# A change to a kernel

A Trainium2 kernel in raw Bass. Each change is traced through the code before it is run; then its result is given, and at the end why.

## The kernel

This version passes the check below. Parts that the changes do not touch are left out, as marked.

~~~python
from contextlib import ExitStack
import numpy as np
import concourse.bass as bass
from concourse import mybir
ALU = mybir.AluOpType
ACT = mybir.ActivationFunctionType
AX = mybir.AxisListType
F32 = mybir.dt.float32
I32 = mybir.dt.int32
F32R = mybir.dt.float32r
BF16 = mybir.dt.bfloat16
U16 = mybir.dt.uint16
P = 128
D = 128
DE = 64
WIN = 64
EPS = 1e-5
NG = 4
GT = 4
TILES = NG * GT
LAG = 2
CLOSE = 3
BR = 128
HI, LO, SOME, EACH = 0, 32, 64, 96
PICKED = (1, 3)
PIECES = 3
SPAN = 5
# ... lines 28 to 32 left out
def gnn_kernel(nc, x, xT, src_pt, dst_pt, dst_flat, base_tab, open_tab, efT,
               W1, b1, W2T, b2, Wg, bg, Wt, bt, gamma, beta, out):
    N = out.shape[0]
    NP = x.shape[0]
    NB, NT, ITERS = shapes(N, dst_pt.shape[1] * P)
    FINAL = ITERS - 1
    assert NP == NB * P and D == P
    NBASE = base_tab.shape[1]
    ROWS_LAST = N - (NB - 1) * P
    SUMS = 2
    LAST = NB - 1
# ... lines 44 to 46 left out
    NQ = len(PICKED)
    PC = GT - 1
    HALF = NB // 2
    with ExitStack() as ctx:
        def sb(name, shape, dt=F32):
            return ctx.enter_context(nc.sbuf_tensor(name, shape, dt))
        def ps(name, shape):
            return ctx.enter_context(nc.psum_tensor(name, shape, F32))
        def sem(name):
            return ctx.enter_context(nc.semaphore(name))
# ... lines 57 to 60 left out
        x_all = sb("x_all", [P, NB, D])
# ... lines 62 to 70 left out
        vec_parts = sb("vec_parts", [1, PIECES, 4 * D], BF16)
# ... lines 72 to 80 left out
        ident = sb("ident", [P, P])
# ... lines 82 to 85 left out
        base_f = sb("base_f", [P, NBASE])
        base_col = sb("base_col", [P, NBASE])
        slack = sb("slack", [P, NBASE])
        rel = sb("rel", [P, NT])
        dst_f = sb("dst_f", [P, NT])
        red = sb("red", [P, 4])
        bad = sb("bad", [P, 4])
        flag = sb("flag", [1, 1], I32)
        aggcnt = sb("aggcnt", [P, 2, NP])
        pst = sb("pst", [P, 2, NB, D])
        idx = sb("idx", [P, NG, GT], I32)
        lhs = sb("lhs", [P, NG, GT * P])
# ... lines 98 to 103 stand in the diff
        onehot = sb("onehot", [P, NG, GT, WIN])
        h = sb("h", [P, NG, GT, D])
        parts = sb("parts", [P, PIECES, NB, D], BF16)
        rest = xT_all[:, :].rearrange("p (b f) -> p b f", f=D)
        node_ids = sb("node_ids", [P, NB, P], U16)
        node_p = sb("node_p", [P, 1])
        src_f = sb("src_f", [P, NQ, ITERS])
        src16 = sb("src16", [ITERS, NQ * P], U16)
        srcb = [sb(f"srcb{q}", [P, P], U16) for q in range(NQ)]
        pick = [sb(f"pick{q}", [P, NB, P], BF16) for q in range(NQ)]
        xT_blk = [sb(f"xT_blk{s}", [P, P]) for s in range(NS)]
        ablk = [sb(f"ablk{s}", [P, P]) for s in range(NS)]
# ... lines 116 to 146 left out
        pre = [ps(f"pre{j}", [P, GT * D]) for j in range(NG)]
        pagg = [ps(f"pagg{r}", [P, 512]) for r in range(SUMS)]
        pnx = ps("pnx", [P, 512])
        pna = ps("pna", [P, 512])
        pflag = pagg[1]
# ... lines 152 to 155 left out
        banks = pre + pagg[0:1]
        XCH = 4
        NCH = -(-NB // XCH)
# ... lines 159 to 190 left out
        src16_out = sem("src16_out")
        srcb_in = [sem(f"srcb_in{q}") for q in range(NQ)]
        part_ready = [sem(f"part_ready{k}") for k in range(PIECES)]
        rest_ready = sem("rest_ready")
        pick_ready = [sem(f"pick_ready{q}") for q in range(NQ)]
        turn_done = sem("turn_done")
        rowsT_ready = sem("rowsT_ready")
        away_ready = sem("away_ready")
        ohT_ready = sem("ohT_ready")
        cnt_half = sem("cnt_half")
        cnt_kept = sem("cnt_kept")
        vec_split = sem("vec_split")
# ... lines 203 to 213 stand in the diff
        ablk_ready = sem("ablk_ready")
        node_x_mm = sem("node_x_mm")
        node_mm = sem("node_mm")
        xg_ready = sem("xg_ready")
        gt_ready = sem("gt_ready")
        th_ready = sem("th_ready")
        upd_ready = sem("upd_ready")
        chain = [sem(f"chain{s}") for s in range(NS)]
        cblk_ready = sem("cblk_ready")
        out_ready = sem("out_ready")
        out_done = sem("out_done")
        g_idx_half = sem("g_idx_half")
# ... lines 226 to 237 left out
        def first(b):
            return isinstance(b, int) and b == 0
        def in_turn(b):
            return (b, 0, b)
# ... lines 242 to 244 left out
        def near(i, j, d):
            up, jj = divmod(j + d, NG)
            ii = i + up if up else i
            if isinstance(ii, int) and not 0 <= ii < ITERS:
                return None
            return ii, jj
        def out_buffer(b):
            return oblk_end[b - (LAST + 1 - OWN)] if isinstance(b, int) and b > LAST - OWN else oblk
        def closed(i, back=0):
            b = i - (LAG + back)
            return None if isinstance(b, int) and b < 0 else b
        def run_iterations(eng, body, between={}):
# ... lines 257 to 260 left out
            with eng.Fori(LAG + 3, FINAL) as i:
                body(i)
            body(FINAL)
        def gathers(j):
            return GT - 1 if j in PICKED else GT
        def gathered(i, j):
            return 16 * GT + i * (16 * gathers(j))
        def load_edges(eng, i, j):
            e0 = (i * TILES + j * GT) * P
            eng.dma_start(dstb[DE:P, j, :],
                          dst_flat[0:1, bass.ds(e0, GT * P)].to_broadcast([WIN, GT * P])).then_inc(edges_in[j], 16)
            eng.dma_start(lhs[0:DE, j, :], efT[:, bass.ds(e0, GT * P)]).then_inc(edges_in[j], 16)
        def load_base(eng, i, j):
            return eng.value_load(base_i[0:1, bass.ds(i * NG + j, 1)], min_val=0, max_val=N)
        def out_store(eng, b):
            eng.wait_ge(out_ready, b + 1)
            if isinstance(b, int) and b == LAST:
# ... lines 278 to 280 left out
        def loop_blocks(eng, stage):
            stage(0)
            with eng.Fori(1, NB - 1) as b:
                stage(b)
            stage(NB - 1)
        @block.sync
        def _(sp):
            sp.dma_start(w1s[:, :], W1[0:D, :]).then_inc(w1s_in, 16)
            for c in range(NCH):
                lo, hi = c * XCH * P, min((c + 1) * XCH, NB) * P
                sp.dma_start(xT_all[:, lo:hi], xT[:, lo:hi]).then_inc(xT_in[c], 16)
            sp.dma_start(w1d[:, :], W1[D:2 * D, :]).then_inc(w1d_in, 16)
            sp.dma_start(b1_bc[:, :], b1.to_broadcast([P, D])).then_inc(b1_in, 16)
            sp.dma_start(win[0:DE, :, :], W1[2 * D:2 * D + DE, :].rearrange("k (a n) -> k a n", a=1)
                         .to_broadcast([DE, NG, D])).then_inc(win_in, 16)
            for t, (table, ready, sent) in enumerate(((psrc_d, psrc_sb, psrc_out), (pdst_d, pdst_sb, pdst_out))):
                for c0, c1 in STORES:
                    lo, hi = c0 * XCH, min(c1 * XCH, NB)
                    sp.wait_ge(ready, c1)
                    sp.dma_start(table.rearrange("(b p) f -> p b f", p=P)[:, lo:hi, :],
                                 pst[:, t, lo:hi, :]).then_inc(sent, 16)
            sp.wait_ge(src16_ready, 1)
            sp.dma_start(src16_d, src16[:, :]).then_inc(src16_out, 16)
            def load_sources(i, j):
                q = PICKED.index(j)
                if not (isinstance(i, int) and i == 1):
                    take_waits(sp)
                    sp.wait_ge(pick_ready[q], i - 1)
                sp.dma_start(srcb[q][:, :],
                             src16_d[bass.ds(i, 1), q * P:(q + 1) * P].to_broadcast([P, P])).then_inc(srcb_in[q], 16)
            def block_load(b, s=0):
                if not first(b) and s == 0:
                    sp.wait_ge(node_x_mm, b)
                sent = blk_in[s]
                sp.dma_start(xT_blk[s][:, :], xT[:, bass.ds(b * P, P)]).then_inc(sent, 16)
                sp.dma_start(x_all[:, bass.ds(b, 1), :].rearrange("p a f -> p (a f)"),
                             x[bass.ds(b * P, P), :]).then_inc(sent, 16)
# ... lines 318 to 324 stand in the diff
                    if not first(i):
                        load_edges(sp, i, j)
                    if first(i) and j == 0:
                        sp.wait_ge(pdst_out, 16 * len(STORES))
                    sp.dma_start(win[DE:P, j, :], pdst_d[bass.ds(base, WIN), :]).then_inc(window_in[j], 16)
                    if j == 1 and closed(i, 1) is not None:
                        block_load(closed(i, 1))
            sp.wait_ge(win_in, 16)
            sp.wait_ge(src16_out, 16)
            sp.wait_ge(flag_ready, 1)
            bad_v = sp.value_load(flag[0:1, 0:1], min_val=0, max_val=3 * P)
            with sp.If(bad_v == 0):
                run_iterations(sp, body)
                block_load(LAST - 1)
                block_load(LAST, LAST_S)
                for b in range(LAST - 3, LAST + 1):
                    out_store(sp, b)
            with sp.Else():
                def load_tile(t):
                    if not isinstance(t, int):
                        sp.wait_ge(g_pre, t)
                    sp.dma_start(sef[:, :], efT[:, bass.ds(t * P, P)]).then_inc(g_ef, 16)
                load_tile(0)
                with sp.Fori(1, NT) as t:
                    load_tile(t)
                loop_blocks(sp, block_load)
            sp.wait_ge(out_done, 16 * NB)
        @block.gpsimd
        def _(pool):
            nc.gpsimd.iota(iota_i[:, :], pattern=[[1, P]], base=0, channel_multiplier=0).then_inc(iota_ready, 1)
            nc.gpsimd.iota(node_i[:, :], pattern=[[0, 1]], base=WIN, channel_multiplier=-1).then_inc(iota_ready, 1)
            pool.wait_ge(src_in, 16)
            for j in range(NG):
                for c in range(GT):
                    nc.gpsimd.indirect_dma_start(
                        out=gath[:, j, c, :], out_offset=None, in_=x,
                        in_offset=bass.IndirectOffsetOnAxis(ap=src_i[:, j * GT + c:j * GT + c + 1], axis=0)
# ... lines 362 to 364 left out
            def body(i):
                if first(i):
                    return
                for j in range(NG):
                    if isinstance(i, int) and i == 1:
# ... lines 370 to 382 left out
            with pool.Else():
                pool.wait_ge(pdst_out, 16 * len(STORES))
                def gather_tile(t):
                    pool.wait_ge(g_idx, t + 1)
                    if not isinstance(t, int):
# ... lines 388 to 397 left out
        def _(act):
# ... lines 399 to 405 left out
            nc.scalar.activation(idx[:, :, :], src_i[:, TILES:2 * TILES].rearrange("p (j c) -> p j c", c=GT),
                                 ACT.Copy).then_inc(idx_ready, 1)
            for j in range(NG):
                load_edges(act, 0, j)
            nc.scalar.activation(aggcnt[:, 0, :].rearrange("p (b f) -> p b f", f=P),
                                 ones[:, :].rearrange("p (a f) -> p a f", a=1).to_broadcast([P, NB, P]),
                                 ACT.Copy, scale=0.0).then_inc(zero_ready, 1)
# ... lines 413 to 420 left out
            def halve():
                act.wait_ge(wgt_in, 16 * 8)
                for w in (wx[:, 0:D], wa[:, 0:D], vec[0:1, 2 * D:3 * D]):
                    nc.scalar.activation(w, w, ACT.Copy, scale=0.5).then_inc(half, 1)
            def keep_fold():
                act.wait_ge(fold_mm, 1)
                nc.scalar.activation(w2a[:, :], pfold[:, 0:2 * D], ACT.Copy).then_inc(fold_ready, 1)
                nc.scalar.activation(vec[0:1, 0:2 * D], pfold[0:1, 2 * D:4 * D], ACT.Copy).then_inc(fold_ready, 1)
            def place_bias():
                act.wait_ge(vec_split, 4)
                act.wait_ge(vec_zero, 2)
                for row, lo in ((SOME, 0), (EACH, 2 * D)):
                    act.dma_start(biasw[row:row + PIECES, 0:2 * D],
                                  vec_parts[0:1, :, lo:lo + 2 * D]).then_inc(bias_in, 16)
            act.wait_ge(flag_ready, 1)
            bad_v = act.value_load(flag[0:1, 0:1], min_val=0, max_val=3 * P)
            def stage_copy(b, s, m):
                if not first(m):
                    act.wait_ge(node_mm, b)
                nc.scalar.activation(ablk[s][:, :], aggcnt[:, 0, bass.ds(b * P, P)], ACT.Copy).then_inc(ablk_ready, 1)
            def stage_xg(b, s, m):
                act.wait_ge(node_x_mm, b + 1)
                if not first(m):
                    act.wait_ge(gt_ready, b)
                nc.scalar.activation(xg[s][:, :], px[s][:, 0:2 * D], ACT.Copy).then_inc(xg_ready, 1)
            def stage_tanh(b, s, m):
                act.wait_ge(gt_ready, b + 1)
                if not first(m):
                    act.wait_ge(upd_ready, b)
                nc.scalar.activation(th[s][:, :], gt[s][:, :], ACT.Tanh).then_inc(th_ready, 1)
            def onehot_T(i, j):
                act.wait_ge(edges_in[j], i * 32 + 32)
                nc.scalar.activation(lhs[DE:P, j, :], dstb[DE:P, j, :], ACT.Abs,
                                     bias=base_col[DE:P, bass.ds(i * NG + j, 1)]).then_inc(away_ready, 1)
                act.wait_ge(away_ready, i * NG + (j + 1))
                nc.scalar.activation(lhs[DE:P, j, :], lhs[DE:P, j, :], ACT.Relu, bias=1.0,
                                     scale=-1.0, accum_out=cnt_win[DE:P, j:j + 1]).then_inc(ohT_ready, 1)
            def next_idx(i, j):
# ... lines 459 to 467 stand in the diff
                nc.scalar.activation(h[:, j, :, :], pre[j][:, :].rearrange("p (c f) -> p c f", f=D),
                                     ACT.Silu).then_inc(h_ready, 1)
                act.wait_ge(ohT_ready, i * NG + (j + 1))
                nc.scalar.activation(cnt_use[DE:P, j, 0:1], cnt_win[DE:P, j:j + 1], ACT.Copy).then_inc(cnt_half, 1)
                act.wait_ge(cnt_half, i * NG + (j + 1))
                nc.scalar.activation(cnt_use[DE:P, j, 1:2], cnt_use[DE:P, j, 0:1], ACT.Identity,
                                     bias=cnt_win[DE:P, j:j + 1], scale=-1.0).then_inc(cnt_kept, 1)
            def body(i):
# ... lines 476 to 481 stand in the diff
                        stage_xg(*in_turn(closed(i)))
# ... lines 483 to 495 stand in the diff
                        stage_tanh(*in_turn(closed(i, 1)))
                    if j == 1 and closed(i, 3) is not None:
                        out_store(act, closed(i, 3))
                    if isinstance(i, int) and i == 2 and j == 1:
                        place_bias()
            with act.If(bad_v == 0):
                act.wait_ge(psrc_sb, NCH)
                nc.scalar.activation(parts[:, 0, :, :], pst[:, 0, :, :], ACT.Copy).then_inc(part_ready[0], 1)
                for j in range(NG):
                    onehot_T(0, j)
                load_weights()
                act.wait_ge(rest_ready, 1)
# ... lines 508 to 513 stand in the diff
                stage_tanh(*ENDING)
            with act.Else():
                load_weights()
                halve()
                keep_fold()
                place_bias()
                def idx_tile(t):
                    if not isinstance(t, int):
                        act.wait_ge(g_gath, 32 * t)
                    nc.scalar.activation(sidx[:, 0:1], src_i[:, bass.ds(t, 1)], ACT.Copy).then_inc(g_idx_half, 1)
                    nc.scalar.activation(sidx[:, 1:2], dst_i[:, bass.ds(t, 1)], ACT.Copy).then_inc(g_idx, 1)
                    act.wait_ge(g_sum, t + 1)
                    if not isinstance(t, int):
                        act.wait_ge(g_mm, t * NB)
# ... lines 528 to 531 left out
                act.wait_ge(g_added, NT * NB)
                def stage(b):
                    stage_copy(*in_turn(b))
                    stage_xg(*in_turn(b))
                    stage_tanh(*in_turn(b))
# ... lines 537 to 539 left out
        def _(pe):
            n = 0
            for w, w_in in ((w1s, w1s_in), (w1d, w1d_in)):
                pe.wait_ge(w_in, 16)
                for c in range(NCH):
                    lo, hi = c * XCH, min((c + 1) * XCH, NB)
                    if w is w1s:
# ... lines 547 to 550 left out
                    for b in range(lo, hi):
                        mm = nc.tensor.matmul(banks[n % len(banks)][:, (b - lo) * D:(b - lo + 1) * D],
                                              lhsT=xT_all[:, b * P:(b + 1) * P], rhs=w[:, :], start=True, stop=True)
                    mm.then_inc(tab_mm, 1)
                    n += 1
                if w is w1s:
# ... lines 557 to 559 left out
                    for q in range(NQ):
                        nc.tensor.matmul(pflag[0:ITERS, (1 + q) * P:(2 + q) * P], lhsT=src_f[:, q, :], rhs=ident[:, :],
# ... lines 562 to 571 left out
            def node_x(b, s, m):
                pe.wait_ge(blk_in[s], m * 32 + 32)
                if not first(m):
                    pe.wait_ge(gt_ready, b)
                nc.tensor.matmul(px[s][:, 0:2 * D], lhsT=xT_blk[s][:, :], rhs=wx[:, :], start=True, stop=False)
            def node_bias(b, s, m):
                if isinstance(b, int):
# ... lines 579 to 583 left out
            def node_agg(b, s, m):
                if isinstance(b, int):
                    pe.wait_ge(fold_ready, 2)
                pe.wait_ge(ablk_ready, b + 1)
                if not first(m):
                    pe.wait_ge(gt_ready, b)
                nc.tensor.matmul(pa[s][:, 0:2 * D], lhsT=ablk[s][:, :], rhs=w2a[:, :],
                                 start=True, stop=True).then_inc(node_mm, 1)
            def pre_products(i, j):
                pe.wait_ge(window_in[j], i * 16 + 16)
                pe.wait_ge(ohT_ready, i * NG + (j + 1))
                if not first(i):
                    pe.wait_ge(h_ready, i * NG + (j + 1 - NG))
# ... lines 597 to 610 stand in the diff
                        mm = nc.tensor.matmul(pre[j][:, PC * D:(PC + 1) * D], lhsT=pick[PICKED.index(j)][:, b, :],
                                              rhs=parts[:, k, b, :], start=False,
                                              stop=(b == NB - 1 and k == PIECES - 1))
                return mm
            def turn_rows(j):
                pe.wait_ge(gath_in[j], 16 * GT)
                if j >= len(turned):
                    pe.wait_ge(rowsT_ready, j + 1 - len(turned))
                for c in range(GT):
                    mm = nc.tensor.matmul(turned[j % len(turned)][:, c * P:(c + 1) * P], lhsT=gath[:, j, c, :],
                                          rhs=ident[:, :], start=True, stop=True)
                mm.then_inc(turn_done, 1)
            def first_rows(j):
                pe.wait_ge(rowsT_ready, j + 1)
                for c in range(GT):
                    nc.tensor.matmul(pre[j][:, c * D:(c + 1) * D], lhsT=h[:, j, c, :], rhs=w1s[:, :],
                                     start=(c == 0), stop=False)
            def first_products(j):
                pe.wait_ge(window_in[j], 16)
                pe.wait_ge(ohT_ready, j + 1)
# ... lines 631 to 666 stand in the diff
                        pe.wait_ge(pdst_sb, NCH)
                    if j > 0:
                        first_rows(j - 1)
                first_rows(NG - 1)
                for j in range(NG):
                    first_products(j)
                run_iterations(pe, body, {1: fold})
# ... lines 674 to 679 stand in the diff
                pe.wait_ge(pdst_sb, NCH)
                fold()
                def sum_tile(t):
                    pe.wait_ge(g_ef, t * 16 + 16)
                    if not isinstance(t, int):
                        pe.wait_ge(g_sum, t)
                    nc.tensor.matmul(pre[0][:, 0:D], lhsT=sef[:, :], rhs=win[0:DE, 0, :],
                                     start=True, stop=True).then_inc(g_pre, 1)
                    pe.wait_ge(g_h, t + 1)
                    take_waits(pe)
                    with pe.Fori(0, NB) as b:
                        pe.wait_ge(g_oh, t * NB + b + 1)
                        nc.tensor.matmul(pagg[0][:, 0:P], lhsT=sh[:, :], rhs=soh[:, :], start=True, stop=True)
                        nc.tensor.matmul(pagg[0][:, P:2 * P], lhsT=ones[:, :], rhs=soh[:, :],
# ... lines 694 to 697 left out
                def stage(b):
                    node_x(*in_turn(b))
                    node_bias(*in_turn(b))
                    node_agg(*in_turn(b))
                loop_blocks(pe, stage)
        @block.vector
        def _(dve):
# ... lines 705 to 711 left out
            nc.vector.tensor_copy(node_f[:, :], node_i[:, :]).then_inc(prep, 1)
            done(3)
            nc.vector.tensor_scalar(node_p[:, :], node_f[:, :], -1.0, float(WIN), ALU.mult, ALU.add).then_inc(prep, 1)
            nc.vector.tensor_scalar(ident[:, :], iota_f[:, :], node_f[:, 0:1], float(WIN), ALU.add,
                                    ALU.is_equal).then_inc(prep, 1)
            dve.wait_ge(src_in, 16)
            for q in range(NQ):
                nc.vector.tensor_copy(src_f[:, q, :], src_i[:, :].rearrange("p (i t) -> p i t", t=TILES)
                                      [:, :, PICKED[q] * GT + PC]).then_inc(srcf_ready, 1)
            done(4)
            nc.vector.tensor_scalar(node_ids[:, :, :], iota_f[:, 0:NB].rearrange("p (b a) -> p b a", a=1)
                                    .to_broadcast([P, NB, P]), float(P), node_p[:, 0:1], ALU.mult,
# ... lines 724 to 729 stand in the diff
            done(10)
            for row in (HI, LO):
                nc.vector.memset(biasw[row:row + 1, 2 * D:2 * D + 1], 1.0).then_inc(vec_zero, 1)
            for s in range(NS):
                nc.vector.memset(cblk[s][EACH:EACH + PIECES, :], 1.0).then_inc(prep, 1)
            dve.wait_ge(tab_in, 48)
            nc.vector.tensor_copy(base_f[:, :], base_i[:, :]).then_inc(prep, 1)
            nc.vector.tensor_copy(dst_f[:, :], dst_i[:, :]).then_inc(prep, 1)
            done(14)
            nc.vector.tensor_scalar(base_col[:, :], base_f[:, :], -1.0, node_f[:, 0:1], ALU.mult,
                                    ALU.add).then_inc(prep, 1)
            nc.vector.tensor_tensor(slack[:, :], base_f[:, :], open_i[:, :], ALU.subtract).then_inc(prep, 1)
            nc.vector.tensor_tensor(rel[:, :].rearrange("p (g t) -> p g t", t=GT),
                                    dst_f[:, :].rearrange("p (g t) -> p g t", t=GT),
                                    base_f[:, :].rearrange("p (g a) -> p g a", a=1).to_broadcast([P, NBASE, GT]),
# ... lines 745 to 750 left out
            nc.vector.tensor_scalar(bad[:, 0:1], red[:, 0:1], float(WIN), None, ALU.is_ge).then_inc(prep, 1)
            nc.vector.tensor_scalar(bad[:, 1:3], red[:, 1:3], 0.0, None, ALU.is_lt).then_inc(prep, 1)
            done(22)
            nc.vector.tensor_reduce(bad[:, 3:4], bad[:, 0:3], AX.X, ALU.add).then_inc(bad_ready, 1)
            for n in range(2 * NCH):
# ... lines 756 to 760 left out
                lo, hi = n % NCH * XCH, min((n % NCH + 1) * XCH, NB)
                bk = banks[n % len(banks)][:, 0:(hi - lo) * D].rearrange("p (b f) -> p b f", f=D)
                dve.wait_ge(tab_mm, n + 1)
                if n < NCH:
                    nc.vector.tensor_copy(pst[:, 0, lo:hi, :], bk).then_inc(psrc_sb, 1)
                else:
                    b1v = b1_bc[:, :].rearrange("p (a f) -> p a f", a=1).to_broadcast([P, hi - lo, D])
                    nc.vector.tensor_tensor(pst[:, 1, lo:hi, :], bk, b1v, ALU.add).then_inc(pdst_sb, 1)
# ... lines 769 to 775 left out
            CHAIN = AT_MOM2 + 2
# ... lines 777 to 780 left out
            def count_rows(b, s, m):
                if not first(m):
                    dve.wait_ge(node_x_mm, b)
                blk = bass.ds(b * P, P)
                nc.vector.tensor_scalar(cblk[s][HI:LO + 1, :], aggcnt[HI:LO + 1, 1, blk], 1.0, None,
                                        ALU.max).then_inc(cnt_ready, 1)
                nc.vector.tensor_scalar(cblk[s][SOME:SOME + PIECES, :], aggcnt[SOME:SOME + PIECES, 1, blk], 0.0, None,
                                        ALU.is_gt).then_inc(cnt_ready, 1)
                dve.wait_ge(cnt_ready, b * 2 + 2)
                nc.vector.scalar_tensor_tensor(out=cblk[s][LO:LO + 1, :], in0=aggcnt[LO:LO + 1, 1, blk], scalar=1.0,
                                               in1=cblk[s][LO:LO + 1, :], op0=ALU.max,
                                               op1=ALU.subtract).then_inc(cblk_ready, 1)
# ... lines 793 to 803 left out
            def gate_sum(b, s, m, per=CHAIN):
# ... lines 805 to 808 left out
                if not first(m):
                    dve.wait_ge(th_ready, b)
                nc.vector.scalar_tensor_tensor(out=gt[s][:, :], in0=pa[s][:, 0:2 * D], scalar=rcp[s][:, :],
                                               in1=xg[s][:, :], op0=ALU.mult, op1=ALU.add).then_inc(gt_ready, 1)
            def mix_in(b, s, m, per=CHAIN):
                dve.wait_ge(th_ready, b + 1)
                dve.wait_ge(blk_in[s], m * 32 + 32)
                if isinstance(b, int):
                    dve.wait_ge(bc_in, 32)
                xv = x_all[:, bass.ds(b, 1), :].rearrange("p a f -> p (a f)")
                nc.vector.tensor_tensor(diff[s][:, :], xv, th[s][:, D:2 * D], ALU.subtract).then_inc(chain[s], 1)
                nc.vector.tensor_tensor(xb[s][:, :], xv, beta_bc[:, :], ALU.add).then_inc(chain[s], 1)
                after(s, m, 2, per)
                nc.vector.scalar_tensor_tensor(out=mix[s][:, :], in0=th[s][:, 0:D], scalar=1.0, in1=diff[s][:, :],
                                               op0=ALU.add, op1=ALU.mult).then_inc(chain[s], 1)
                after(s, m, AT_MOM1, per)
                nc.vector.scalar_tensor_tensor(out=upd[s][:, :], in0=mix[s][:, :], scalar=0.5,
                                               in1=th[s][:, D:2 * D], op0=ALU.mult, op1=ALU.add).then_inc(upd_ready, 1)
                dve.wait_ge(upd_ready, b + 1)
                nc.vector.bn_stats(stats[s][:, :], upd[s][:, :]).then_inc(chain[s], 1)
                after(s, m, AT_MOM1 + 1, per)
                if not isinstance(b, int):
                    take_waits(dve)
                nc.vector.bn_aggr(mvs[:, 0, :], stats[s][:, :]).then_inc(chain[s], 1)
            def rsqrt_pair(s, m, per=CHAIN):
                after(s, m, AT_RSTD, per)
                nc.vector.tensor_scalar(nhv[:, :], mvs[:, :, 1], EPS, -0.5, ALU.add, ALU.mult).then_inc(chain[s], 1)
                after(s, m, AT_RSTD + 1, per)
                nc.vector.tensor_scalar(yi[:, :], nhv[:, :].bitcast(I32), -0.5, MAGIC,
                                        ALU.mult, ALU.add).then_inc(chain[s], 1)
                for step in range(NEWTON):
# ... lines 840 to 845 left out
                    nc.vector.scalar_tensor_tensor(out=rstd[:, :], in0=yst[:, :], scalar=1.5, in1=y,
                                                   op0=ALU.add, op1=ALU.mult).then_inc(chain[s], 1)
            def norm_in(b, s, m, per=CHAIN):
# ... lines 849 to 852 left out
                nc.vector.scalar_tensor_tensor(out=ysum[s][:, :], in0=scaled[s][:, :], scalar=rstd[:, 0:1],
                                               in1=xb[s][:, :], op0=ALU.mult, op1=ALU.add).then_inc(chain[s], 1)
            def moments_out(b, s, m, mv, per=CHAIN):
# ... lines 856 to 858 left out
                if not isinstance(b, int):
                    take_waits(dve)
                nc.vector.bn_aggr(mv, stats[s][:, :]).then_inc(chain[s], 1)
            def norm_out(b, s, mv, y):
                if out_buffer(b) is oblk and not first(b):
# ... lines 864 to 866 left out
            def norm_one(b, s, m, per):
                after(s, m, CHAIN, per)
                nc.vector.tensor_scalar(nhv_one[:, :], mv_one[:, 1:2], EPS, -0.5, ALU.add, ALU.mult).then_inc(chain[s], 1)
                after(s, m, CHAIN + 1, per)
                nc.vector.tensor_scalar(yi_one[:, :], nhv_one[:, :].bitcast(I32), -0.5, MAGIC,
                                        ALU.mult, ALU.add).then_inc(chain[s], 1)
                for step in range(NEWTON):
# ... lines 874 to 876 left out
                                                   op0=ALU.mult, op1=ALU.mult).then_inc(chain[s], 1)
                    after(s, m, CHAIN + 3 + 2 * step, per)
                    nc.vector.scalar_tensor_tensor(out=rstd_one[:, :], in0=yst_one[:, :], scalar=1.5, in1=y,
                                                   op0=ALU.add, op1=ALU.mult).then_inc(chain[s], 1)
                after(s, m, CHAIN_ONE, per)
                norm_out(b, s, mv_one[:, 0:1], rstd_one[:, :])
            def prepare(i, j):
                if not first(i):
                    dve.wait_ge(agg_done, i * NG + (j + 1 - NG))
                i0 = iota_f[:, 0:WIN].rearrange("p (a w) -> p a w", a=1).to_broadcast([P, GT, WIN])
                r0 = (rel[:, bass.ds(i * TILES + j * GT, GT)].rearrange("p (k a) -> p k a", a=1)
# ... lines 888 to 912 stand in the diff
                if not first(b):
                    after(0, b, AT_APPLY, CHAIN)
                    norm_out(b - 1, 0, mvs[:, 1, 0:1], rstd[:, 1:2])
                norm_in(b, 0, b)
            def body(i):
                for j in range(NG):
                    if isinstance(i, int) and i == FINAL and j == CLOSE:
                        return
                    if not first(i):
                        add_rows(i, j)
                    back = near(i, j, -1)
                    if back:
# ... lines 925 to 949 stand in the diff
                count_rows(*in_turn(LAST - 1))
                moments_out(*in_turn(LAST - 2), mvs[:, 1, :])
                add_rows(FINAL, NG - 1)
                base = load_base(dve, FINAL, NG - 1)
                gate_sum(*in_turn(LAST - 1))
                mix_in(*in_turn(LAST - 1))
                add_window(FINAL, NG - 1, base)
                dve.wait_ge(added, ITERS * NG)
                count_rows(*ENDING)
                rsqrt_pair(0, LAST - 1)
                gate_sum(*ENDING)
                after(0, LAST - 1, AT_APPLY, CHAIN)
                norm_out(LAST - 2, 0, mvs[:, 1, 0:1], rstd[:, 1:2])
                norm_in(*in_turn(LAST - 1))
                moments_out(*in_turn(LAST - 1), mvs[:, 1, :])
                mix_in(*ENDING)
# ... lines 966 to 972 left out
            with dve.If(bad_v == 0):
                prepare(0, 0)
                for j in range(NG):
# ... lines 976 to 978 left out
                    if j == 1:
                        dve.wait_ge(part_ready[0], 1)
# ... lines 981 to 986 left out
            with dve.Else():
                def sum_tile(t):
                    dve.wait_ge(g_pre, t + 1)
                    dve.wait_ge(g_gath, t * 32 + 32)
                    if not isinstance(t, int):
                        dve.wait_ge(g_h, t)
                    nc.vector.tensor_tensor(pre[1][:, 0:D], pre[0][:, 0:D], sgath[:, 0, :], ALU.add).then_inc(g_sum0, 1)
                    dve.wait_ge(g_sum0, t + 1)
                    nc.vector.tensor_tensor(pre[1][:, 0:D], pre[1][:, 0:D], sgath[:, 1, :], ALU.add).then_inc(g_sum, 1)
                    if not isinstance(t, int):
                        dve.wait_ge(g_oh, t * NB)
                    nc.vector.tensor_copy(shift[:, :], dst_f[:, bass.ds(t, 1)]).then_inc(g_shift, 1)
                    with dve.Fori(0, NB) as b:
                        dve.wait_ge(g_shift, t * (NB + 1) + b + 1)
                        nc.vector.tensor_scalar(soh[:, :], iota_f[:, :], shift[:, 0:1], None,
                                                ALU.is_equal).then_inc(g_oh, 1)
                        dve.wait_ge(g_oh, t * NB + b + 1)
                        nc.vector.tensor_scalar(shift[:, :], shift[:, :], float(P), None,
                                                ALU.subtract).then_inc(g_shift, 1)
                        dve.wait_ge(g_mm, t * NB + b + 1)
                        w = aggcnt[:, 0:2, bass.ds(b * P, P)]
                        nc.vector.tensor_tensor(w, w, pagg[0][:, 0:2 * P].rearrange("p (a w) -> p a w", a=2),
                                                ALU.add).then_inc(g_added, 1)
                    dve.wait_ge(g_added, t * NB + NB)
# ... lines 1011 to 1015 left out
                def stage(b):
                    count_rows(*in_turn(b))
                    gate_sum(*in_turn(b), CHAIN_ONE)
                    mix_in(*in_turn(b), CHAIN_ONE)
                    rsqrt_pair(0, b, CHAIN_ONE)
                    norm_in(*in_turn(b), CHAIN_ONE)
                    moments_out(*in_turn(b), mv_one[:, :], CHAIN_ONE)
                    norm_one(*in_turn(b), CHAIN_ONE)
                loop_blocks(dve, stage)
def kernel(x, src, dst, edge_attr_64, L0_gnn_W1, L0_gnn_b1, L0_gnn_W2, L0_gnn_b2, L0_gnn_Wg, L0_gnn_bg,
# ... lines 1026 to 1035 left out
    opened = np.array([[P * max(i - LAG + (j >= CLOSE), 0) for j in range(NG)] for i in range(iters)], np.int32)
    arrays = {
        "x": x_p, "xT": x_p.T, "src_pt": src_p.reshape(-1, P).T, "dst_pt": dst_p.reshape(nt, P).T,
        "dst_flat": dst_p.reshape(1, -1), "base_tab": dst_p[::GT * P].reshape(1, -1),
# ... lines 1040 to 1052 left out
~~~

## The check

Each version is built for the chip and then run in the instruction-level simulator with its race detector on. The run must end, and the outputs must be finite and agree with the reference within bounds. A version can fail by a data race, a semaphore race, a deadlock, NaN or inf, wrong values, a read of memory that it has not written, or a refusal by the build. The simulator fills memory that was never written with NaN and refuses most reads of bytes that still belong to an earlier tile. The race detector takes semaphore waits and drains, with what follows from them, as order. Queue order serves between TensorE's matmuls and transposes, except in the row-tile case below; on another engine it does not order a compute instruction's write after an earlier compute instruction's read, whatever the distance. It also counts as data races, when nothing orders them, two engines on one PSUM bank and 32-partition quadrant, reads included; two matmuls from different row tiles of one tiling mode into one bank and quadrant; and two Pool instructions in which different Q7 cores both read or both write the same 16 partitions, the cores being counted from each operand's start partition. A wait on an engine's compute instruction covers its earlier compute instructions. Most reads of SBUF or PSUM bytes last written under another tensor's name are refused, padding included.

## Change 1, to the kernel above

~~~diff
--- before.py
+++ after.py
@@ -98,6 +98,8 @@
         cnt_win = sb("cnt_win", [P, NG])
         cnt_use = sb("cnt_use", [P, NG, 2], BF16)
         ident16 = sb("ident16", [P, P], BF16)
+        pair = sb("pair", [P, WIN])
+        sums = [sb(f"sums{r}", [P, D]) for r in range(SUMS)]
         dstb = sb("dstb", [P, NG, GT * P], I32)
         win = sb("win", [P, NG, D])
         gath = sb("gath", [P, NG, GT, D])
@@ -203,11 +205,14 @@
         bias_in = sem("bias_in")
         cnt_ready = sem("cnt_ready")
         oh_ready = sem("oh_ready")
-        pre_done = sem("pre_done")
+        pre_done = [sem(f"pre_done{j}") for j in range(NG)]
         sum_done = sem("sum_done")
         h_ready = sem("h_ready")
         zero_ready = sem("zero_ready")
         agg_done = sem("agg_done")
+        sums_kept = sem("sums_kept")
+        pair_ready = sem("pair_ready")
+        shift_done = sem("shift_done")
         added = sem("added")
         passed = sem("passed")
         blk_in = [sem(f"blk_in{s}") for s in range(NS)]
@@ -318,7 +323,7 @@
             def body(i):
                 for j in range(NG):
                     if not first(i):
-                        sp.wait_ge(pre_done, i * NG + (j - NG + 1))
+                        sp.wait_ge(pre_done[j], i)
                     if not first(i) and j + 1 in PICKED:
                         load_sources(i, j + 1)
                     base = load_base(sp, i, j)
@@ -459,9 +464,14 @@
                 act.wait_ge(gath_in[j], gathered(i, j))
                 nc.scalar.activation(idx[:, j, :], src_i[:, bass.ds(i * TILES + (TILES + j * GT), GT)],
                                      ACT.Copy).then_inc(idx_ready, 1)
+            def keep_sums(i, j):
+                act.wait_ge(agg_done, i * NG + (j + 1))
+                if not (first(i) and j < SUMS):
+                    act.wait_ge(shift_done, i * NG + (j + 1 - SUMS))
+                nc.scalar.activation(sums[j % SUMS][:, :], pagg[j % SUMS][:, 0:D], ACT.Copy).then_inc(sums_kept, 1)
             def silu(i, j):
                 if first(i):
-                    act.wait_ge(pre_done, j + 1)
+                    act.wait_ge(pre_done[j], 1)
                 else:
                     act.wait_ge(sum_done, i * NG + (j + 1 - NG))
                     act.wait_ge(agg_done, i * NG + (j + 1 - NG))
@@ -476,6 +486,8 @@
                 for j in range(NG):
                     if not (isinstance(i, int) and (i in (0, FINAL) or i == 1 and j == 0)):
                         next_idx(i, j)
+                    if near(i, j, -1):
+                        keep_sums(*near(i, j, -1))
                     if isinstance(i, int) and i == FINAL and j == CLOSE:
                         act.wait_ge(added, i * NG + CLOSE)
                         stage_copy(*in_turn(closed(i)))
@@ -483,13 +495,13 @@
                         silu(i, j)
                         break
                     silu(i, j)
-                    if j == CLOSE and closed(i) is not None:
-                        act.wait_ge(added, i * NG + CLOSE)
-                        stage_copy(*in_turn(closed(i)))
                     if first(i) and j == NG - 1:
                         next_idx(1, 0)
                     if near(i, j, 3) and not first(near(i, j, 3)[0]):
                         onehot_T(*near(i, j, 3))
+                    if j == CLOSE and closed(i) is not None:
+                        act.wait_ge(added, i * NG + CLOSE)
+                        stage_copy(*in_turn(closed(i)))
                     if j == 3 and closed(i) is not None:
                         stage_xg(*in_turn(closed(i)))
                     if j == 0 and closed(i, 1) is not None:
@@ -508,6 +520,7 @@
                 nc.scalar.activation(parts[:, 1, :, :], rest, ACT.Copy).then_inc(part_ready[1], 1)
                 run_iterations(act, body, {1: halve, 2: keep_fold})
                 stage_tanh(*in_turn(LAST - 1))
+                keep_sums(FINAL, NG - 1)
                 act.wait_ge(added, ITERS * NG)
                 stage_copy(*ENDING)
                 stage_xg(*ENDING)
@@ -597,14 +610,14 @@
                 for c in range(GT):
                     mm = nc.tensor.matmul(pre[j][:, c * D:(c + 1) * D], lhsT=lhs[:, j, c * P:(c + 1) * P],
                                           rhs=win[:, j, :], start=True, stop=not (c == PC and j in PICKED))
-                if j in PICKED:
-                    if isinstance(i, int) and i == 1:
-                        for k in range(PIECES):
-                            pe.wait_ge(part_ready[k], 1)
-                    pe.wait_ge(pick_ready[PICKED.index(j)], i)
-                    picked_rows(j, 0, HALF)
-                else:
-                    mm.then_inc(pre_done, 1)
+                if not (j in PICKED):
+                    mm.then_inc(pre_done[j], 1)
+            def open_picks(i, j):
+                if isinstance(i, int) and i == 1:
+                    for k in range(PIECES):
+                        pe.wait_ge(part_ready[k], 1)
+                pe.wait_ge(pick_ready[PICKED.index(j)], i)
+                picked_rows(j, 0, HALF)
             def picked_rows(j, lo, hi):
                 for b in range(lo, hi):
                     for k in range(PIECES):
@@ -631,36 +644,46 @@
                 for c in range(GT):
                     mm = nc.tensor.matmul(pre[j][:, c * D:(c + 1) * D], lhsT=lhs[:, j, c * P:(c + 1) * P],
                                           rhs=win[:, j, :], start=False, stop=(c == GT - 1))
-                mm.then_inc(pre_done, 1)
+                mm.then_inc(pre_done[j], 1)
             def agg_products(i, j):
                 pe.wait_ge(oh_ready, i * NG + (j + 1))
                 pe.wait_ge(h_ready, i * NG + (j + 1))
                 if not (first(i) and j < SUMS):
                     pe.wait_ge(added, i * NG + (j + 1 - SUMS))
                 for c in range(GT):
-                    nc.tensor.matmul(pagg[j % SUMS][:, 0:WIN], lhsT=h[:, j, c, :], rhs=onehot[:, j, c, :],
-                                     start=(c == 0), stop=(c == GT - 1))
+                    half_of = (c % 2) * WIN
+                    nc.tensor.matmul(pagg[j % SUMS][half_of:half_of + WIN, 0:D], lhsT=onehot[:, j, c, :],
+                                     rhs=h[:, j, c, :], start=(c < 2), stop=(c >= 2))
                 pe.wait_ge(cnt_kept, i * NG + (j + 1))
                 for k in range(2):
-                    mm = nc.tensor.matmul(pagg[j % SUMS][:, WIN:2 * WIN],
+                    mm = nc.tensor.matmul(pagg[j % SUMS][:, D + WIN:D + 2 * WIN],
                                           lhsT=cnt_use[DE:P, j, k:k + 1].to_broadcast([WIN, P]),
                                           rhs=ident16[DE:P, DE:P], start=(k == 0), stop=(k == 1))
                 mm.then_inc(agg_done, 1)
+            def shift_sums(i, j):
+                pe.wait_ge(sums_kept, i * NG + (j + 1))
+                nc.tensor.matmul(pagg[j % SUMS][:, D:D + WIN], lhsT=sums[j % SUMS][:, :], rhs=pair[:, :],
+                                 start=True, stop=True).then_inc(shift_done, 1)
             def body(i):
                 for j in range(NG):
                     if near(i, j, -1):
                         agg_products(*near(i, j, -1))
                     if j == 0 and closed(i, 1) is not None:
                         node_agg(*in_turn(closed(i, 1)))
-                    if near(i, j, 1) and (j + 1) % NG in PICKED and not first(near(i, j, 1)[0]):
-                        picked_rows((j + 1) % NG, HALF, NB).then_inc(pre_done, 1)
                     if near(i, j, 2) and not first(near(i, j, 2)[0]):
                         pre_products(*near(i, j, 2))
+                    if near(i, j, -1):
+                        shift_sums(*near(i, j, -1))
+                    if near(i, j, 1) and (j + 1) % NG in PICKED and not first(near(i, j, 1)[0]):
+                        picked_rows((j + 1) % NG, HALF, NB).then_inc(pre_done[(j + 1) % NG], 1)
+                    if near(i, j, 2) and (j + 2) % NG in PICKED and not first(near(i, j, 2)[0]):
+                        open_picks(*near(i, j, 2))
                     if j == 3 and closed(i) is not None:
                         node_x(*in_turn(closed(i)))
                         node_bias(*in_turn(closed(i)))
             with pe.If(bad_v == 0):
                 pe.wait_ge(prep, PREP)
+                pe.wait_ge(pair_ready, 1)
                 for j in range(NG):
                     turn_rows(j)
                     if j == 1:
@@ -674,6 +697,7 @@
                 node_x(*ENDING)
                 node_agg(*in_turn(LAST - 1))
                 agg_products(FINAL, NG - 1)
+                shift_sums(FINAL, NG - 1)
                 node_bias(*ENDING)
                 node_agg(*ENDING)
             with pe.Else():
@@ -724,6 +748,7 @@
                                     ALU.add).then_inc(prep, 1)
             done(5)
             nc.vector.tensor_copy(ident16[:, :], ident[:, :]).then_inc(prep, 1)
+            nc.vector.tensor_tensor(pair[:, :], ident[:, 0:WIN], ident[:, WIN:P], ALU.add).then_inc(pair_ready, 1)
             nc.vector.memset(biasw[:, :], 0.0).then_inc(prep, 1)
             for s in range(NS):
                 nc.vector.memset(cblk[s][:, :], 0.0).then_inc(prep, 1)
@@ -888,25 +913,26 @@
                       .to_broadcast([P, GT, WIN]))
                 nc.vector.tensor_tensor(onehot[:, j, :, :], i0, r0, ALU.is_equal).then_inc(oh_ready, 1)
             def add_rows(i, j):
-                dve.wait_ge(pre_done, i * NG + (j + 1))
+                dve.wait_ge(pre_done[j], i + 1)
                 dve.wait_ge(gath_in[j], gathered(i, j))
                 z = pre[j][:, 0:gathers(j) * D].rearrange("p (c f) -> p c f", f=D)
                 nc.vector.tensor_tensor(z, z, gath[:, j, 0:gathers(j), :], ALU.add).then_inc(sum_done, 1)
-            def pick_sources(i, j):
+            def pick_sources(i, j, lo, hi):
                 q = PICKED.index(j)
                 dve.wait_ge(srcb_in[q], i * 16)
-                for b0 in range(0, NB, SPAN):
+                for b0 in range(lo, hi, SPAN):
                     pk = nc.vector.tensor_tensor(pick[q][:, b0:b0 + SPAN, :],
                                                  srcb[q][:, :].rearrange("p (a e) -> p a e", a=1)
                                                  .to_broadcast([P, SPAN, P]), node_ids[:, b0:b0 + SPAN, :],
                                                  ALU.is_equal)
-                pk.then_inc(pick_ready[q], 1)
+                if hi == NB:
+                    pk.then_inc(pick_ready[q], 1)
             def add_window(i, j, base):
-                dve.wait_ge(agg_done, i * NG + (j + 1))
+                dve.wait_ge(shift_done, i * NG + (j + 1))
                 if not (first(i) and j == 0):
                     dve.wait_ge(added, i * NG + j)
                 w = aggcnt[:, :, bass.ds(base, WIN)]
-                nc.vector.tensor_tensor(w, w, pagg[j % SUMS][:, 0:2 * WIN]
+                nc.vector.tensor_tensor(w, w, pagg[j % SUMS][:, D:D + 2 * WIN]
                                         .rearrange("p (a w) -> p a w", w=WIN), ALU.add).then_inc(added, 1)
             def norm_pair(b):
                 rsqrt_pair(0, b)
@@ -925,25 +951,28 @@
                         base = load_base(dve, *back)
                     if near(i, j, 1):
                         prepare(*near(i, j, 1))
-                    if back:
-                        add_window(*back, base)
                     if first(i) and j == 0:
                         dve.wait_ge(part_ready[1], 1)
                         nc.vector.tensor_tensor(parts[:, 2, :, :], rest, parts[:, 1, :, :],
                                                 ALU.subtract).then_inc(part_ready[2], 1)
-                    if j == CLOSE and closed(i) is not None:
-                        dve.wait_ge(added, i * NG + CLOSE)
-                        count_rows(*in_turn(closed(i)))
-                    if j in PICKED and near(i, j, NG):
-                        pick_sources(*near(i, j, NG))
                     if j == 0 and closed(i, 1) is not None:
                         gate_sum(*in_turn(closed(i, 1)))
-                    if j == 1 and closed(i, 1) is not None:
-                        mix_in(*in_turn(closed(i, 1)))
                     if j == 2 and closed(i, 1) is not None:
                         norm_pair(closed(i, 1))
                     if j == 3 and closed(i, 1) is not None:
                         moments_out(*in_turn(closed(i, 1)), mvs[:, 1, :])
+                    picks = j in PICKED and near(i, j, NG)
+                    if picks:
+                        pick_sources(*near(i, j, NG), 0, 2 * SPAN)
+                    if back:
+                        add_window(*back, base)
+                    if j == CLOSE and closed(i) is not None:
+                        dve.wait_ge(added, i * NG + CLOSE)
+                        count_rows(*in_turn(closed(i)))
+                    if picks:
+                        pick_sources(*near(i, j, NG), 2 * SPAN, NB)
+                    if j == 1 and closed(i, 1) is not None:
+                        mix_in(*in_turn(closed(i, 1)))
             def close_last():
                 add_window(FINAL, CLOSE - 1, load_base(dve, FINAL, CLOSE - 1))
                 dve.wait_ge(added, FINAL * NG + CLOSE)
~~~

### Trace

1. Inventory, in diff order.
- New SBUF `pair` [P,64] and `sums0/1` [P,128], 1280 bytes per partition in all.
- `pre_done` becomes four semaphores. New `sums_kept`, `pair_ready`, `shift_done`.
- sync: waits `pre_done[j] >= i`.
- scalar: `keep_sums` copies `pagg[r][:, 0:D]` to `sums[r]`, placed before `silu`. `onehot_T` now precedes `stage_copy`. One `keep_sums(FINAL, NG - 1)` in the tail.
- tensor: `pre_products` loses its pick part to `open_picks`. `agg_products` swaps operands and writes two 64-partition halves. Counts move to columns 192:256. `shift_sums` writes columns 128:192. Body order changes and the tail gains a shift.
- vector: `pair` is built, `pick_sources` is split, `add_window` waits on `shift_done` and reads 128:256, and the body is reordered.

2. Arithmetic of the sums. `lhsT=onehot[:, j, c, :]` is [128,64] and `rhs=h` is [128,128], giving [64,128]. c=0 goes to partitions 0:64, c=1 to 64:128, both with start; c=2 and c=3 add to them. Does c=1's start erase the bits of c=0? The Trainium skill's PSUM page makes the zero region the bank times the quadrants written, so c=0 clears quadrants 0,1 and c=1 clears 2,3. Each half keeps its own bits. Then `sums.T @ pair`, with pair[p,w] = ident[p,w] + ident[p,w+64], gives [D,64] with both halves added. That is the feature-by-window layout of `aggcnt[:, 0]`.

3. Later starts in the same bank. The count matmul k=0 starts after c=3 is issued and clears only bits; k=1 adds to columns 192:256. `shift_sums` starts after both counts and touches 128:192. No open group is cut. The window read `D:D + 2 * WIN` splits into a=0 (128:192, sums) and a=1 (192:256, counts). Widths match `w` [P,2,64]. The bank has 512 columns.

4. Row tiles. The sums use K=128 and M=64, the counts K=64 at rows 64:128 with M=128, the shift K=128 and M=128. No two different row tiles of one mode meet. Start partitions 0 and 64 are legal column tiles, and all new operands are fp32 in SBUF with PSUM output.

5. Who writes `pair`? It follows `done(5)`; `node_ids` follows `done(4)` and `ident` was written before it, so `ident` is complete. It increments `pair_ready`, not `prep`, so the later `done(10)`, `done(14)`, `done(22)` counts keep their values. The tensor branch has `pe.wait_ge(pair_ready, 1)`.

6. Banks and reuse, with k = 4i+j. `keep_sums` k waits `agg_done >= k+1`; the shift waits `sums_kept >= k+1`; `add_window` waits `shift_done >= k+1`; the next sums for this bank (k+2) wait `added >= k+1`. So tensor, scalar, tensor, vector, tensor alternate on the bank. `sums[k%2]` is rewritten at k after `shift_done >= k-1`, covering shift k-2. First trips k=0,1 skip it rightly. The early flag use of `pagg[1]` columns 128:384 now overlaps written columns. Its reader's line is left out; a vector reader there precedes `prepare`, which `oh_ready` covers, and a scalar one precedes `silu`, which `h_ready` covers.

7. `pre_done` split. `first_products` gives each 1; every later iteration adds one per j, from `pre_products` for j=0,2 and from the second half of `picked_rows` for j=1,3. `add_rows(i,j)` wants i+1; sync wants i before reloading slot j for i. For i=1, j=3: value 1 comes from `first_products(3)`. At i=5, value 5 is iteration 4. Each has one producing engine.

8. Picks. Tensor step k: sums k-1, `pre_products` k+2, shift k-1, second half of k+1, opening of k+2. PICKED is odd only, so the two pick operations are in different steps. Column PC was the last start in its bank, so its bits stay set. `pick_sources(i+1, j)` follows `add_rows(i, j)`, whose `pre_done[j] >= i+1` is after the last read of `pick[q]`. The increment sits on the `hi == NB` call, and a wait on it covers the earlier chunks. SPAN alignment: cut 10 keeps chunks of 5. NB is not printed; at NB=10 the second call would leave `pk` unbound, but nothing printed gives that size.

9. Deadlock, middle trip. Vector `add_window` k-1 needs shift k-1, which stands behind `pre_products` k+2. That needs `ohT_ready` for k+2, made in scalar step k-1, and a window load whose sync wait is on k-2. If `onehot_T` stood behind `stage_copy`, would j=3 close a cycle? Scalar (i,3) now issues `keep_sums(i,2)`, `silu`, `onehot_T`, and only then waits `added >= 4i+3`. That count needs shift (i,2), whose inputs are `keep_sums(i,2)` and `onehot_T(i+1,1)` from scalar step (i,2). No cycle.

10. `gate_sum` ahead of `add_window` at j=0: it needs `node_agg`, issued before the shift in tensor step (i,0), and `stage_xg` from scalar (i-1,3). `open_picks` k+2 needs the picks made in vector step k-2. Both arrive without the later window.

11. Last trip. Scalar (FINAL,3) does `keep_sums(FINAL,2)` before waiting on `added`, so `close_last` can add window 2. Then `stage_tanh(LAST - 1)` needs `gate_sum(LAST - 1)`, which precedes vector's final `add_window`. Tensor has `node_agg(LAST - 1)` before the final sums. `keep_sums(FINAL,3)`, the shift, and `added = 4*ITERS` follow.

12. Reordered vector neighbours. Do same-engine reuses lose cover? Chain calls keep the order gate (j=0), mix (1), norm (2), moments (3). `mix_in` waits `th_ready`, which follows `gt_ready` of the same block and covers the earlier read of `xb`. The wait `th_ready >= b` in the previous block's `mix_in` covers the old `rcp` read of `gate_sum`. `count_rows` waits `node_x_mm`. On scalar, rewriting `cnt_win` in `onehot_T` k+3 follows `wait_ge(cnt_half, k+1)`, which covers the read by `cnt_kept` at k-1.

13. Weighing. No fault is found on the printed lines. The riskiest new access is scalar's read of `pagg` between two tensor writes of one bank; `pe.wait_ge(sums_kept, i * NG + (j + 1))` closes it, with `added` guarding the next group. Remaining doubt lies in unseen sizes and the bank aliases. The forecast is a pass.

Verdict before the run: it passes the check (chance of passing: 85 in 100).

### Result

The version passed the check. It also gave the right result on a Trainium2 chip.

## Why change 1 passed

A near version failed with a data race:

~~~text
PsumBankConflict: PSUM bank conflict (core 0): DVE READ(pre1) and the earlier PE WRITE(pre1) both use PSUM bank 1, partitions 0-31, and nothing orders them: the earlier instruction is PE instruction #205 and engine DVE is only synchronized with PE instructions through #179.
Prior Instruction I-2222 :  PE Matmult out=[dt.float32@pre1_set+384:[[512, 128], [1, 128]]] in=[dt.bfloat16@parts_set+5760:[[9600, 128], [1, 128]], dt.bfloat16@pick0_set+2560:[[3200, 128], [1, 128]]] start_tensor_calc=False stop_tensor_calc=False tile_size=(128, 128) tile_position=(0, 0) 
[cut]
~~~

From that version to this one (the hunks that bear on the fault; 3 others are left out):

~~~diff
--- before.py
+++ after.py
@@ -206,5 +206,5 @@
         cnt_ready = sem("cnt_ready")
         oh_ready = sem("oh_ready")
-        pre_done = sem("pre_done")
+        pre_done = [sem(f"pre_done{j}") for j in range(NG)]
         sum_done = sem("sum_done")
         h_ready = sem("h_ready")
@@ -612,5 +612,5 @@
                                           rhs=win[:, j, :], start=True, stop=not (c == PC and j in PICKED))
                 if not (j in PICKED):
-                    mm.then_inc(pre_done, 1)
+                    mm.then_inc(pre_done[j], 1)
             def open_picks(i, j):
                 if isinstance(i, int) and i == 1:
@@ -676,5 +676,5 @@
                         shift_sums(*near(i, j, -1))
                     if near(i, j, 1) and (j + 1) % NG in PICKED and not first(near(i, j, 1)[0]):
-                        picked_rows((j + 1) % NG, HALF, NB).then_inc(pre_done, 1)
+                        picked_rows((j + 1) % NG, HALF, NB).then_inc(pre_done[(j + 1) % NG], 1)
                     if near(i, j, 2) and (j + 2) % NG in PICKED and not first(near(i, j, 2)[0]):
                         open_picks(*near(i, j, 2))
@@ -914,5 +914,5 @@
                 nc.vector.tensor_tensor(onehot[:, j, :, :], i0, r0, ALU.is_equal).then_inc(oh_ready, 1)
             def add_rows(i, j):
-                dve.wait_ge(pre_done, i * NG + (j + 1))
+                dve.wait_ge(pre_done[j], i + 1)
                 dve.wait_ge(gath_in[j], gathered(i, j))
                 z = pre[j][:, 0:gathers(j) * D].rearrange("p (c f) -> p c f", f=D)
~~~

The easiest break is the tensor engine's new order. At `body` steps j=0 and j=2, `pre_products` for window k+2, which is not in `PICKED`, now increments before `picked_rows` finishes window k+1.

With one shared `pre_done`, `add_rows` for k+1 waits for count k+2. The increment belonging to window k+2 supplies that count while window k+1 is still accumulating. The near version shows it. Vector reads `pre1` while PE instruction #205, a matmul from `pick0_set` and `parts_set` at `pre1_set+384`, is unordered; Vector is synchronised only through #179. Offset 384 is `PC * D`. The operand offsets give b=20 and k=1, so this is the second half of the picks (`HALF` is 12 for the 25 blocks that the printed strides imply).

Here `picked_rows((j + 1) % NG, HALF, NB).then_inc(pre_done[(j + 1) % NG], 1)` and `dve.wait_ge(pre_done[j], i + 1)` tie each count to its own bank, incremented once per iteration.

The counting argument comes from the code: a shared count does not say which window incremented it. The bank conflict is the message's rule, and the Trainium skill's PSUM page calls it a hardware error. This version passed on the chip; the near version on a chip is not run.

The trace in hindsight. The forecast was right. Step 7 decided it: one producing engine per bank, one increment per iteration, and the wait for i+1. Step 8 printed the order `pre_products` k+2 before the second half of k+1, but no step said that a shared count would then be met early. Step 13 named the `pagg` read as the riskiest, not `pre`.

Step 8's doubt about `NB` closes: stride 3200 over 128 gives 25, so the second call covers blocks 10 to 24 and `pk` is bound. Step 6's reader of the flag columns rested on left-out lines; the pass settles it for the checker.

To carry over. When a reorder lets a later window's matmuls increment before an earlier window's, check whether a shared count can be met by the wrong window's increment. Count each bank's own increments against its reader's wait.
